# A change to a kernel

A Trainium2 kernel in Tile for eight cores. Each change is traced through the code before it is run; then its result is given, and at the end why.

## The inputs

From the reference program:

~~~python
kernel_name = 'mk_flamingo_gated_d1_seqx_r4_610644'
~~~

The reference program's inputs, by name, type and shape, before any split over the cores:

~~~text
x: bfloat16 [1, 2048, 256]
ctx_1024: bfloat16 [1, 1601, 256]
g_xattn: bfloat16 [1]
g_ffn: bfloat16 [1]
L0_xattn_Wq: bfloat16 [256, 32]
L0_xattn_bq: bfloat16 [32]
L0_xattn_Wk: bfloat16 [256, 32]
L0_xattn_bk: bfloat16 [32]
L0_xattn_Wv: bfloat16 [256, 32]
L0_xattn_bv: bfloat16 [32]
L0_xattn_Wo: bfloat16 [32, 256]
L0_xattn_bo: bfloat16 [256]
L0_ffn_router_w: bfloat16 [256, 8]
L0_ffn_router_b: bfloat16 [8]
L0_ffn_w1: bfloat16 [8, 256, 1024]
L0_ffn_b1: bfloat16 [8, 1024]
L0_ffn_w2: bfloat16 [8, 1024, 256]
L0_ffn_b2: bfloat16 [8, 256]
~~~

## The kernel

This version passes the check below.

~~~python
import concourse.bass as bass
import concourse.tile as tile
from concourse import mybir
from concourse.masks import make_identity
from concourse.kernels.custom_comms.mesh import tile_mesh_allgather_device, tile_mesh_alltoall_device
F32 = mybir.dt.float32
BF16 = mybir.dt.bfloat16
ACTF = mybir.ActivationFunctionType
ALU = mybir.AluOpType
AX = mybir.AxisListType
ENG = mybir.EngineType
S = 2048
SK = 1601
D = 256
NT = 13
E = 8
DFF = 1024
TOPK = 512
SCALE = 1.0 / (32.0 ** 0.5)
GROUPS = [list(range(8))]
NPASS = 5
def input_shard_spec():
    return {"x": (None, ("core_a", "core_b", "hbm"), None)}
def kernel(tc, ins, outs):
    nc = tc.nc
    out = outs[0]
    ins = {k: v[:] for k, v in ins.items()}
    x = ins["x"][0]
    ctx = ins["ctx_1024"][0]
    with tc.sbuf_pool(name="const", bufs=1) as cp, \
            tc.sbuf_pool(name="work", bufs=2) as wp, \
            tc.manual_schedule(engines={ENG.PE, ENG.Activation, ENG.DVE, ENG.SP}):
        body(tc, nc, ins, out, x, ctx, cp, wp)
def body(tc, nc, ins, out, x, ctx, cp, wp):
    with tc.psum_pool(name="ps_h", bufs=2) as ps_h, \
            tc.psum_pool(name="ps_o", bufs=1) as ps_o, \
            tc.psum_pool(name="ps_m", bufs=1) as ps_m:
        x_sb = cp.tile([128, 2, D], BF16, name="x_sb")
        c_sb = cp.tile([128, NT, D], BF16, name="c_sb")
        wqkv = cp.tile([128, 3, 2, 32], BF16, name="wqkv")
        brow = cp.tile([1, 2, 32], BF16, name="brow")
        bvb = cp.tile([128, 32], BF16, name="bvb")
        wo = cp.tile([33, D], BF16, name="wo")
        gl = cp.tile([128, 2], BF16, name="gl")
        wr_b = cp.tile([128, 2, E], BF16, name="wr_b")
        rb_b = cp.tile([128, E], BF16, name="rb_b")
        b1n = cp.tile([64, 128], BF16, name="b1n")
        b2 = cp.tile([E, D], BF16, name="b2")
        nc.sync.dma_start(out=x_sb[:, 0], in_=x[0:128])
        for a, b in ((0, 4), (4, 8), (8, 12)):
            nc.sync.dma_start(out=c_sb[:, a:b], in_=ctx[a * 128:b * 128].rearrange("(t p) d -> p t d", p=128))
            if a == 0:
                nc.sync.dma_start(out=x_sb[:, 1], in_=x[128:256])
        nc.sync.dma_start(out=c_sb[0:65, 12], in_=ctx[1536:1601])
        nc.scalar.dma_start(out=wqkv[:, 0], in_=ins["L0_xattn_Wq"].rearrange("(k p) c -> p k c", p=128))
        nc.scalar.dma_start(out=wqkv[:, 1], in_=ins["L0_xattn_Wk"].rearrange("(k p) c -> p k c", p=128))
        nc.scalar.dma_start(out=brow[:, 0], in_=ins["L0_xattn_bq"].unsqueeze(0))
        nc.scalar.dma_start(out=brow[:, 1], in_=ins["L0_xattn_bk"].unsqueeze(0))
        nc.scalar.dma_start(out=wqkv[:, 2], in_=ins["L0_xattn_Wv"].rearrange("(k p) c -> p k c", p=128))
        nc.scalar.dma_start(out=bvb[:], in_=ins["L0_xattn_bv"].partition_broadcast(128))
        w1 = [cp.tile([128, 2, DFF], BF16, name=f"w1_{e}") for e in range(E)]
        w2 = [cp.tile([128, 8, D], BF16, name=f"w2_{e}") for e in range(E)]
        def load_w1(e):
            nc.sync.dma_start(out=w1[e][:], in_=ins["L0_ffn_w1"][e].rearrange("(k p) f -> p k f", p=128))
        load_w1(0)
        nc.sync.dma_start(out=b1n[:], in_=ins["L0_ffn_b1"].rearrange("e (f p) -> (e f) p", p=128))
        nc.sync.dma_start(out=wo[0:32], in_=ins["L0_xattn_Wo"])
        nc.sync.dma_start(out=wo[32:33], in_=ins["L0_xattn_bo"].unsqueeze(0))
        nc.sync.dma_start(out=gl[:, 0:1], in_=ins["g_xattn"].partition_broadcast(128))
        load_w1(1)
        nc.sync.dma_start(out=gl[:, 1:2], in_=ins["g_ffn"].partition_broadcast(128))
        nc.sync.dma_start(out=wr_b[:], in_=ins["L0_ffn_router_w"].rearrange("(k p) e -> p k e", p=128))
        nc.sync.dma_start(out=rb_b[:], in_=ins["L0_ffn_router_b"].partition_broadcast(128))
        nc.sync.dma_start(out=b2[:], in_=ins["L0_ffn_b2"])
        for e in range(2, E):
            load_w1(e)
        for e in range(E):
            nc.sync.dma_start(out=w2[e][:], in_=ins["L0_ffn_w2"][e].rearrange("(f p) d -> p f d", p=128))
        idb = cp.tile([128, 128], BF16, name="idb")
        make_identity(nc, idb[:])
        warm = cp.tile([128, 1], F32, name="warm")
        nc.vector.memset(warm[:], 0.0)
        nc.scalar.activation(warm[:], warm[:], ACTF.Exp)
        wqa = cp.tile([128, 2, 2, 4, 32], BF16, name="wqa")
        nc.gpsimd.memset(wqa[:], 0.0)
        mhalf = cp.tile([128, 2], F32, name="mhalf")
        nc.gpsimd.memset(mhalf[:], -0.5)
        rows = cp.tile([1, 6, 4, 32], BF16, name="rows")
        nc.gpsimd.memset(rows[:], 0.0)
        for hh in range(4):
            nc.gpsimd.memset(rows[:, hh, :, 1 + 4 * hh:5 + 4 * hh], 1.0)
        nc.gpsimd.memset(rows[:, 5, :, 0:1], 1.0)
        ones = cp.tile([128, 128], BF16, name="ones")
        nc.gpsimd.memset(ones[:], 1.0)
        va = cp.tile([128, NT, 8, 5], BF16, name="va")
        nc.gpsimd.memset(va[:, :, :, 4:5], 1.0)
        idf = cp.tile([128, 128], F32, name="idf")
        make_identity(nc, idf[:])
        iot = cp.tile([128, NPASS, 32], F32, name="iot")
        io0 = cp.tile([128, 32], F32, name="io0")
        nc.gpsimd.iota(io0[:], [[1, 32]], base=0, channel_multiplier=0, allow_small_or_imprecise_dtypes=True)
        for i in range(NPASS):
            st = 32.0 ** -(i + 1)
            nc.gpsimd.tensor_scalar(iot[:, i], io0[:], st, -sum(32.0 ** -(k + 1) for k in range(i)), ALU.mult, ALU.add)
        ots = []
        for t in range(2):
            ot = cp.tile([33, 128], BF16, name=f"ot{t}")
            nc.gpsimd.memset(ot[32:33], 1.0)
            ots.append(ot)
        def stats(src, nm):
            st = wp.tile([128, 6], F32, name="st", tag="st")
            mv = wp.tile([128, 2], F32, name="mv", tag="mv")
            nc.vector.bn_stats(st[:], src)
            nc.vector.bn_aggr(mv[:], st[:])
            ve = wp.tile([128, 1], F32, name="ve", tag="ve")
            nc.vector.tensor_scalar(ve[:], mv[:, 1:2], 1e-5, None, ALU.add)
            rs = wp.tile([128, 1], F32, name="rs", tag="rs")
            nc.gpsimd.tensor_tensor(rs[:], ve[:], mhalf[:, 0:1], ALU.pow)
            return mv, rs
        cols = cp.tile([128, 6], F32, name="cols")
        xnt = cp.tile([128, 2, 2, 128], BF16, name="xnt")
        qbd = [cp.tile([128, 4, 128], BF16, name=f"qbd{t}") for t in range(2)]
        def qpath(t, mv, rs):
            xn = wp.tile([128, D], BF16, name="xn", tag="xn")
            nc.vector.tensor_scalar(xn[:], x_sb[:, t], mv[:, 0:1], rs[:, 0:1], ALU.subtract, ALU.mult)
            pxt = ps_m.tile([128, 2, 128], BF16, name="pxt", tag="m")
            for k in range(2):
                nc.tensor.transpose(pxt[:, k], xn[:, k * 128:(k + 1) * 128], idb[:])
            nc.vector.tensor_copy(xnt[:, t], pxt[:])
            pq = ps_m.tile([128, 128], F32, name="pq", tag="m")
            for k in range(2):
                nc.tensor.matmul(pq[:], lhsT=wqa[:, 0, k].rearrange("p g r -> p (g r)"), rhs=xnt[:, t, k], start=k == 0, stop=k == 1)
            nc.vector.scalar_tensor_tensor(
                qbd[t][:], pq[:].unsqueeze(1).to_broadcast([128, 4, 128]), cols[:, 4:5],
                cols[:, 0:4].unsqueeze(2).to_broadcast([128, 4, 128]), ALU.add, ALU.mult)
        ct = cp.tile([128, 2, NT, 128], BF16, name="ct")
        kt = cp.tile([128, NT * 128], BF16, name="kt")
        chunk = {}
        def kv_a(c):
            js = range(4 * c, min(4 * c + 4, NT))
            n = len(js)
            ptr = ps_h.tile([128, 2, 512], BF16, name="ptr", tag="h")
            for i, j in enumerate(js):
                w = 128 if j < 12 else 65
                for k in range(2):
                    nc.tensor.transpose(ptr[:, k, i * 128:i * 128 + w], c_sb[0:w, j, k * 128:(k + 1) * 128], idb[0:w, 0:w])
            w = (n - 1) * 128 + (128 if c < 3 else 65)
            ctf = ct[:].rearrange("p k t q -> p k (t q)")
            if c == 0:
                nc.vector.tensor_copy(ctf[:, 0, 0:w], ptr[:, 0, 0:w])
                nc.scalar.copy(ctf[:, 1, 0:w], ptr[:, 1, 0:w])
            else:
                nc.vector.tensor_copy(ctf[:, :, c * 512:c * 512 + w], ptr[:, :, 0:w])
            return js, n, w, ctf
        def kv_b(c, js, n, w, ctf):
            pk = ps_h.tile([128, 512], F32, name="pk", tag="h")
            for k in range(2):
                nc.tensor.matmul(pk[:, 0:w], lhsT=wqa[:, 1, k].rearrange("p g r -> p (g r)"),
                                 rhs=ctf[:, k, c * 512:c * 512 + w], start=k == 0, stop=k == 1)
            if c == 0:
                nc.scalar.activation(kt[:, c * 512:c * 512 + w], pk[:, 0:w], ACTF.Identity, bias=cols[:, 5:6])
            else:
                nc.vector.tensor_scalar(kt[:, c * 512:c * 512 + w], pk[:, 0:w], cols[:, 5:6], None, ALU.add)
            pv = ps_m.tile([128, 4, 32], F32, name="pv", tag="m")
            for i, j in enumerate(js):
                w = 128 if j < 12 else 65
                for k in range(2):
                    nc.tensor.matmul(pv[0:w, i], lhsT=ct[:, k, j, 0:w], rhs=wqkv[:, 2, k], start=k == 0, stop=k == 1)
            w = 128 if c < 3 else 65
            nc.vector.tensor_tensor(
                va[0:w, 4 * c:4 * c + n, :, 0:4],
                pv[0:w, 0:n].rearrange("p t (h d) -> p t h d", h=8),
                bvb[0:w].rearrange("p (h d) -> p h d", h=8).unsqueeze(1).to_broadcast([w, n, 8, 4]), ALU.add)
        x1 = cp.tile([128, 2, D], F32, name="x1")
        p_all = cp.tile([128, 2, E], F32, name="p_all")
        xtb = cp.tile([128, 2, 2, 128], BF16, name="xtb")
        tg = cp.tile([128, 2], F32, name="tg")
        wr = cp.tile([128, 2, E], F32, name="wr")
        rb = cp.tile([128, E], F32, name="rb")
        b1c = cp.tile([128, 64], F32, name="b1c")
        def scores(ps_s, t, j):
            w = 128 if j < 12 else 65
            s = ps_s.tile([128, 2, 512], F32, name="s", tag="s")
            for half in range(2):
                g = 32 * (2 * (j % 2) + half)
                nc.tensor.matmul(s[0:w, half], lhsT=kt[g:g + 17, j * 128:j * 128 + w],
                                 rhs=qbd[t][g:g + 17].rearrange("p h q -> p (h q)"), start=True, stop=True)
            ex = wp.tile([128, 8, 128], BF16, name="ex", tag="ex", bufs=3)
            nc.scalar.activation(ex[0:w].rearrange("p h q -> p (h q)"), s[0:w].rearrange("p a b -> p (a b)"), ACTF.Exp, scale=SCALE)
            return ex
        def av(o, ex, j):
            w = 128 if j < 12 else 65
            for h in range(8):
                nc.tensor.matmul(o[:, h], lhsT=ex[0:w, h], rhs=va[0:w, j, h], start=(j == 0 and h == 0),
                                 stop=(j == NT - 1 and h == 7), skip_group_check=True)
        def post(t, o, fill=lambda k: None):
            r = wp.tile([128, 8], F32, name="r", tag="r")
            nc.vector.reciprocal(r[:], o[:, :, 4])
            on = wp.tile([128, 8, 4], BF16, name="on", tag="on")
            nc.vector.tensor_tensor(on[:], o[:, :, 0:4], r[:].unsqueeze(2).to_broadcast([128, 8, 4]), ALU.mult)
            fill(0)
            pt = ps_m.tile([32, 128], BF16, name="pt", tag="m")
            nc.tensor.transpose(pt[:], on[:].rearrange("p h d -> p (h d)"), idb[:])
            fill(1)
            nc.vector.tensor_copy(ots[t][0:32], pt[:])
            pp = ps_m.tile([128, D], F32, name="pp", tag="m")
            nc.tensor.matmul(pp[:], lhsT=ots[t][:], rhs=wo[:], start=True, stop=True)
            fill(2)
            nc.vector.scalar_tensor_tensor(x1[:, t], pp[:], tg[:, 0:1], x_sb[:, t], ALU.mult, ALU.add)
            mv, rs = stats(x1[:, t], "p")
            fill(3)
            x2 = wp.tile([128, D], F32, name="x2", tag="x2")
            nc.vector.tensor_scalar(x2[:], x1[:, t], mv[:, 0:1], rs[:, 0:1], ALU.subtract, ALU.mult)
            px = ps_m.tile([128, 2, 128], F32, name="px", tag="m")
            for k in range(2):
                nc.tensor.transpose(px[:, k], x2[:, k * 128:(k + 1) * 128], idf[:])
            fill(4)
            xtf = wp.tile([128, 2, 128], F32, name="xtf", tag="xtf")
            nc.vector.tensor_copy(xtb[:, t], px[:])
            nc.vector.tensor_copy(xtf[:], px[:])
            pl = ps_m.tile([128, E], F32, name="pl", tag="m")
            for k in range(2):
                nc.tensor.matmul(pl[:], lhsT=xtf[:, k], rhs=wr[:, k], start=k == 0, stop=k == 1)
            fill(5)
            lg = wp.tile([128, E], F32, name="lg", tag="lg")
            nc.vector.tensor_tensor(lg[:], pl[:], rb[:], ALU.add)
            nm = wp.tile([128, 1], F32, name="nm", tag="nm")
            nc.vector.tensor_reduce(nm[:], lg[:], AX.X, ALU.max, negate=True)
            ss = wp.tile([128, 1], F32, name="ss", tag="ss")
            nc.scalar.activation(lg[:], lg[:], ACTF.Exp, bias=nm[:], accum_out=ss[:])
            fill(6)
            rr = wp.tile([128, 1], F32, name="rr", tag="rr")
            nc.vector.reciprocal(rr[:], ss[:])
            nc.vector.tensor_scalar(p_all[:, t], lg[:], rr[:], None, ALU.mult)
        h1 = {}
        def mm1(t, g, act=0):
            e, fq = divmod(g, 2)
            if fq == 0:
                h1[t, e] = cp.tile([128, 8, 128], BF16, name=f"h1_{t}_{e}")
            ht = h1[t, e]
            ph = ps_h.tile([128, 4, 128], F32, name="ph", tag="h")
            for i in range(4):
                f = fq * 4 + i
                for k in range(2):
                    nc.tensor.matmul(ph[:, i], lhsT=w1[e][:, k, f * 128:(f + 1) * 128], rhs=xtb[:, t, k], start=k == 0, stop=k == 1)
            b = b1c[:, g * 4:g * 4 + 4]
            n = 4 - act
            hu = wp.tile([128, 4, 128], BF16, name="hu", tag="hu", bufs=3)
            nc.vector.tensor_tensor(hu[:, 0:n], ph[:, 0:n], b[:, 0:n].unsqueeze(2).to_broadcast([128, n, 128]), ALU.add)
            for i in range(n, 4):
                nc.scalar.activation(ht[:, fq * 4 + i], ph[:, i], ACTF.Relu, bias=b[:, i:i + 1])
            nc.gpsimd.tensor_scalar(ht[:, fq * 4:fq * 4 + n], hu[:, 0:n], 3.0e38, 0.0, ALU.min, ALU.max)
        mv0, rs0 = stats(x_sb[:, 0], "q")
        for i in range(2):
            for par in range(2):
                nc.vector.tensor_copy(wqa[:, i, :, 2 * par:2 * par + 2, 1:17],
                                      wqkv[:, i].rearrange("p k (h c) -> p k h c", h=2))
        for i in range(2):
            for par in range(2):
                nc.vector.tensor_copy(rows[:, 4 + i, 2 * par:2 * par + 2, 1:17], brow[:, i].rearrange("o (h c) -> o h c", h=2))
        pcol = ps_o.tile([128, 6], F32, name="pcol", tag="o")
        for c in range(6):
            nc.tensor.matmul(pcol[:, c:c + 1], lhsT=rows[:, c].rearrange("o g r -> o (g r)"), rhs=ones[0:1, 0:1], start=True, stop=True)
        nc.vector.tensor_copy(cols[:], pcol[:])
        with tc.psum_pool(name="ps_s", bufs=2) as ps_s:
            qpath(0, mv0, rs0)
            ch0 = kv_a(0)
            kv_b(0, *ch0)
            exs = {}
            o0 = ps_o.tile([128, 8, 5], F32, name="o", tag="o")
            for j in range(NT):
                exs[j] = scores(ps_s, 0, j)
                c = j // 4 + 1
                if j % 4 == 0 and c < 4:
                    chunk[c] = kv_a(c)
                if j % 4 == 1 and c < 4:
                    kv_b(c, *chunk[c])
                if j == 6:
                    mv1, rs1 = stats(x_sb[:, 1], "q")
                    qpath(1, mv1, rs1)
                if j == 11:
                    nc.vector.tensor_copy(wr[:], wr_b[:])
                    nc.vector.tensor_copy(rb[:], rb_b[:])
                    pb1 = ps_m.tile([128, 64], BF16, name="pb1", tag="m")
                    nc.tensor.transpose(pb1[:], b1n[:], idb[0:64, 0:64])
                    nc.vector.tensor_copy(b1c[:], pb1[:])
                if j >= 1:
                    av(o0, exs[j - 1], j - 1)
            nc.scalar.activation(tg[:], gl[:], ACTF.Tanh)
            exs[0, 1] = scores(ps_s, 1, 0)
            av(o0, exs[NT - 1], NT - 1)
            ex1 = {0: exs[0, 1]}
            def fill_a(k):
                if k == 2:
                    ex1[1] = scores(ps_s, 1, 1)
            post(0, o0, fill_a)
            o1 = ps_o.tile([128, 8, 5], F32, name="o", tag="o")
            g = 0
            for j in range(NT):
                if j + 1 not in ex1 and j + 1 < NT:
                    ex1[j + 1] = scores(ps_s, 1, j + 1)
                if j % 2 == 0 and g < 16:
                    mm1(0, g)
                    g += 1
                av(o1, ex1[j], j)
        def fill_b(k):
            nonlocal g
            if g < 16:
                mm1(0, g, act=0)
                g += 1
        post(1, o1, fill_b)
        ev = cp.tile([128, 8, 2], F32, name="ev")
        tile_mesh_alltoall_device(tc, ev[:], p_all[:], "R p t S -> S p R t", replica_groups=GROUPS)
        lo = cp.tile([128, NPASS + 1], F32, name="lo")
        nc.vector.memset(lo[:, 0:1], 0.0)
        while g < 16:
            mm1(0, g, act=1)
            g += 1
        g = 0
        for _ in range(5):
            mm1(1, g, act=1)
            g += 1
        for i in range(NPASS):
            thr = wp.tile([128, 32], F32, name="thr", tag="thr")
            nc.vector.tensor_scalar(thr[:], iot[:, i], lo[:, i:i + 1], None, ALU.add)
            cm = wp.tile([128, 32, 16], BF16, name="cm", tag="cm")
            nc.vector.tensor_tensor(cm[:], ev[:].rearrange("p a b -> p (a b)").unsqueeze(1).to_broadcast([128, 32, 16]),
                                    thr[:].unsqueeze(2).to_broadcast([128, 32, 16]), ALU.is_ge)
            cn = wp.tile([128, 32], BF16, name="cn", tag="cn")
            with nc.allow_low_precision("counts up to 16 are exact in bf16"):
                nc.vector.tensor_reduce(cn[:], cm[:], AX.X, ALU.add)
            pc = ps_o.tile([128, 32], F32, name="pc", tag="o")
            nc.tensor.matmul(pc[:], lhsT=ones[:], rhs=cn[:], start=True, stop=True)
            if g < 16:
                mm1(1, g, act=2)
                g += 1
            ok = wp.tile([128, 32], F32, name="ok", tag="ok")
            nk = wp.tile([128, 1], F32, name="nk", tag="nk")
            nc.vector.tensor_scalar(ok[:], pc[:], float(TOPK) - 0.5, None, ALU.is_ge, ALU.add, accum_out=nk[:])
            nc.vector.scalar_tensor_tensor(lo[:, i + 1:i + 2], nk[:], 32.0 ** -(i + 1), lo[:, i:i + 1], ALU.mult, ALU.add)
        mine = cp.tile([128, 1], F32, name="mine")
        nc.vector.tensor_scalar(mine[:], lo[:, NPASS:NPASS + 1], -sum(32.0 ** -(k + 1) for k in range(NPASS)), None, ALU.add)
        tha = cp.tile([128, 8, 1], F32, name="tha")
        tile_mesh_allgather_device(tc, tha[:], mine[:], "R p f -> S p R f", replica_groups=GROUPS)
        while g < 16:
            mm1(1, g, act=1)
            g += 1
        with tc.psum_pool(name="ps_y", bufs=4, reuse_waits="tile") as ps_y:
            gt = cp.tile([128, 2, E], F32, name="gt")
            y = cp.tile([128, 2, D], BF16, name="y")
            def mm2(t, e):
                py = ps_y.tile([128, 2, D], F32, name="py", tag="y")
                for i in range(2):
                    for f in range(8):
                        nc.tensor.matmul(py[:, i], lhsT=h1[t, e + i][:, f], rhs=w2[e + i][:, f], start=f == 0, stop=f == 7)
                return py
            def gate(t, e, py):
                for i in range(2):
                    nc.vector.scalar_tensor_tensor(x1[:, t] if e + i < 7 else y[:, t], py[:, i], gt[:, t, e + i:e + i + 1], x1[:, t], ALU.mult, ALU.add)
            pys = [mm2(0, e) for e in range(0, E, 2)]
            nc.vector.tensor_tensor(gt[:], p_all[:], tha[:].rearrange("p a b -> p (b a)").unsqueeze(1).to_broadcast([128, 2, E]), ALU.is_ge)
            nc.vector.scalar_tensor_tensor(gt[:], gt[:], tg[:, 1:2], p_all[:], ALU.mult, ALU.mult)
            def bias2(t):
                pg = ps_m.tile([E, 128], F32, name="pg", tag="m")
                nc.tensor.transpose(pg[:], gt[:, t], idf[:])
                gtt = wp.tile([E, 128], BF16, name="gtt", tag="gtt")
                nc.vector.tensor_copy(gtt[:], pg[:])
                pb = ps_m.tile([128, D], F32, name="pb", tag="m")
                nc.tensor.matmul(pb[:], lhsT=gtt[:], rhs=b2[:], start=True, stop=True)
                nc.vector.tensor_tensor(x1[:, t], x1[:, t], pb[:], ALU.add)
            ya = cp.tile([128, 2, 8, D], BF16, name="ya")
            def send(t):
                tile_mesh_allgather_device(tc, ya[:, t], y[:, t], "R p d -> S p R d", replica_groups=GROUPS)
                nc.sync.dma_start(out=out[0].rearrange("(r t p) d -> t p r d", p=128, t=2)[t], in_=ya[:, t])
            bias2(0)
            for i, e in enumerate(range(0, E, 2)):
                gate(0, e, pys[i])
            send(0)
            bias2(1)
            for e in range(0, E, 2):
                gate(1, e, mm2(1, e))
            send(1)
~~~

## The check

Each version is built for the chip and then run in the instruction-level simulator with its race detector on. The run must end, and the outputs must be finite and agree with the reference within bounds. A version can fail by a data race, a semaphore race, a deadlock, NaN or inf, wrong values, a read of memory that it has not written, or a refusal by the build. The simulator fills memory that was never written with NaN and refuses most reads of bytes that still belong to an earlier tile. Tile gives a tile its slot at its first write; tiles of one tag take their slots in the order in which the code first writes them, while other ready work may be reordered; a deadlock over slots is found when the kernel is built. The race detector takes semaphore waits and drains, with what follows from them, as order. Queue order serves between TensorE's matmuls and transposes, except in the row-tile case below; on another engine it does not order a compute instruction's write after an earlier compute instruction's read, whatever the distance. It also counts as data races, when nothing orders them, two engines on one PSUM bank and 32-partition quadrant, reads included; two matmuls from different row tiles of one tiling mode into one bank and quadrant; and two Pool instructions in which different Q7 cores both read or both write the same 16 partitions, the cores being counted from each operand's start partition. A wait on an engine's compute instruction covers its earlier compute instructions. Most reads of SBUF or PSUM bytes last written under another tensor's name are refused, padding included.

## Change 1, to the kernel above

~~~diff
--- before.py
+++ after.py
@@ -19,6 +19,9 @@
 SCALE = 1.0 / (32.0 ** 0.5)
 GROUPS = [list(range(8))]
 NPASS = 5
+LOCAL = 577
+KW = [128, 128, 128, 128, 65, 128]
+KWJ = [128, 128, 128, 128, 65] + [128] * 8
 def input_shard_spec():
     return {"x": (None, ("core_a", "core_b", "hbm"), None)}
 def kernel(tc, ins, outs):
@@ -36,7 +39,7 @@
             tc.psum_pool(name="ps_o", bufs=1) as ps_o, \
             tc.psum_pool(name="ps_m", bufs=1) as ps_m:
         x_sb = cp.tile([128, 2, D], BF16, name="x_sb")
-        c_sb = cp.tile([128, NT, D], BF16, name="c_sb")
+        c_sb = cp.tile([128, 6, D], BF16, name="c_sb")
         wqkv = cp.tile([128, 3, 2, 32], BF16, name="wqkv")
         brow = cp.tile([1, 2, 32], BF16, name="brow")
         bvb = cp.tile([128, 32], BF16, name="bvb")
@@ -46,45 +49,46 @@
         rb_b = cp.tile([128, E], BF16, name="rb_b")
         b1n = cp.tile([64, 128], BF16, name="b1n")
         b2 = cp.tile([E, D], BF16, name="b2")
-        nc.sync.dma_start(out=x_sb[:, 0], in_=x[0:128])
-        for a, b in ((0, 4), (4, 8), (8, 12)):
-            nc.sync.dma_start(out=c_sb[:, a:b], in_=ctx[a * 128:b * 128].rearrange("(t p) d -> p t d", p=128))
-            if a == 0:
-                nc.sync.dma_start(out=x_sb[:, 1], in_=x[128:256])
-        nc.sync.dma_start(out=c_sb[0:65, 12], in_=ctx[1536:1601])
+        warm = cp.tile([128, 1], F32, name="warm")
+        dummy = cp.tile([128, 512], BF16, name="dummy")
+        nc.vector.memset(warm[:], 0.0)
+        nc.vector.memset(dummy[:], 0.0)
+        nc.gpsimd.dma_start(out=brow[:, 0], in_=ins["L0_xattn_bq"].unsqueeze(0))
+        nc.gpsimd.dma_start(out=brow[:, 1], in_=ins["L0_xattn_bk"].unsqueeze(0))
         nc.scalar.dma_start(out=wqkv[:, 0], in_=ins["L0_xattn_Wq"].rearrange("(k p) c -> p k c", p=128))
         nc.scalar.dma_start(out=wqkv[:, 1], in_=ins["L0_xattn_Wk"].rearrange("(k p) c -> p k c", p=128))
-        nc.scalar.dma_start(out=brow[:, 0], in_=ins["L0_xattn_bq"].unsqueeze(0))
-        nc.scalar.dma_start(out=brow[:, 1], in_=ins["L0_xattn_bk"].unsqueeze(0))
+        nc.scalar.activation(warm[:], warm[:], ACTF.Exp)
+        nc.sync.dma_start(out=x_sb[:, 0], in_=x[0:128])
+        nc.sync.dma_start(out=c_sb[:, 0:4], in_=ctx[0:512].rearrange("(t p) d -> p t d", p=128))
         nc.scalar.dma_start(out=wqkv[:, 2], in_=ins["L0_xattn_Wv"].rearrange("(k p) c -> p k c", p=128))
         nc.scalar.dma_start(out=bvb[:], in_=ins["L0_xattn_bv"].partition_broadcast(128))
+        pid = nc.sync.partition_id()
+        nc.sync.dma_start(out=c_sb[:, 5], in_=ctx[bass.ds(pid * 128 + LOCAL, 128)])
+        nc.sync.dma_start(out=c_sb[0:65, 4], in_=ctx[512:LOCAL])
+        nc.sync.dma_start(out=x_sb[:, 1], in_=x[128:256])
         w1 = [cp.tile([128, 2, DFF], BF16, name=f"w1_{e}") for e in range(E)]
         w2 = [cp.tile([128, 8, D], BF16, name=f"w2_{e}") for e in range(E)]
         def load_w1(e):
             nc.sync.dma_start(out=w1[e][:], in_=ins["L0_ffn_w1"][e].rearrange("(k p) f -> p k f", p=128))
-        load_w1(0)
         nc.sync.dma_start(out=b1n[:], in_=ins["L0_ffn_b1"].rearrange("e (f p) -> (e f) p", p=128))
         nc.sync.dma_start(out=wo[0:32], in_=ins["L0_xattn_Wo"])
         nc.sync.dma_start(out=wo[32:33], in_=ins["L0_xattn_bo"].unsqueeze(0))
         nc.sync.dma_start(out=gl[:, 0:1], in_=ins["g_xattn"].partition_broadcast(128))
-        load_w1(1)
+        load_w1(0)
         nc.sync.dma_start(out=gl[:, 1:2], in_=ins["g_ffn"].partition_broadcast(128))
         nc.sync.dma_start(out=wr_b[:], in_=ins["L0_ffn_router_w"].rearrange("(k p) e -> p k e", p=128))
         nc.sync.dma_start(out=rb_b[:], in_=ins["L0_ffn_router_b"].partition_broadcast(128))
         nc.sync.dma_start(out=b2[:], in_=ins["L0_ffn_b2"])
-        for e in range(2, E):
+        for e in range(1, E):
             load_w1(e)
         for e in range(E):
             nc.sync.dma_start(out=w2[e][:], in_=ins["L0_ffn_w2"][e].rearrange("(f p) d -> p f d", p=128))
+        mhalf = cp.tile([128, 1], F32, name="mhalf")
+        nc.gpsimd.memset(mhalf[:], -0.5)
         idb = cp.tile([128, 128], BF16, name="idb")
         make_identity(nc, idb[:])
-        warm = cp.tile([128, 1], F32, name="warm")
-        nc.vector.memset(warm[:], 0.0)
-        nc.scalar.activation(warm[:], warm[:], ACTF.Exp)
         wqa = cp.tile([128, 2, 2, 4, 32], BF16, name="wqa")
         nc.gpsimd.memset(wqa[:], 0.0)
-        mhalf = cp.tile([128, 2], F32, name="mhalf")
-        nc.gpsimd.memset(mhalf[:], -0.5)
         rows = cp.tile([1, 6, 4, 32], BF16, name="rows")
         nc.gpsimd.memset(rows[:], 0.0)
         for hh in range(4):
@@ -92,85 +96,91 @@
         nc.gpsimd.memset(rows[:, 5, :, 0:1], 1.0)
         ones = cp.tile([128, 128], BF16, name="ones")
         nc.gpsimd.memset(ones[:], 1.0)
-        va = cp.tile([128, NT, 8, 5], BF16, name="va")
+        va = cp.tile([128, 5, 8, 5], BF16, name="va")
         nc.gpsimd.memset(va[:, :, :, 4:5], 1.0)
+        kvo = cp.tile([128, 168], BF16, name="kvo")
+        nc.gpsimd.memset(kvo[:, 128:168], 1.0)
+        kvg = cp.tile([128, 8, 168], BF16, name="kvg")
         idf = cp.tile([128, 128], F32, name="idf")
-        make_identity(nc, idf[:])
         iot = cp.tile([128, NPASS, 32], F32, name="iot")
         io0 = cp.tile([128, 32], F32, name="io0")
-        nc.gpsimd.iota(io0[:], [[1, 32]], base=0, channel_multiplier=0, allow_small_or_imprecise_dtypes=True)
-        for i in range(NPASS):
-            st = 32.0 ** -(i + 1)
-            nc.gpsimd.tensor_scalar(iot[:, i], io0[:], st, -sum(32.0 ** -(k + 1) for k in range(i)), ALU.mult, ALU.add)
-        ots = []
-        for t in range(2):
-            ot = cp.tile([33, 128], BF16, name=f"ot{t}")
-            nc.gpsimd.memset(ot[32:33], 1.0)
-            ots.append(ot)
-        def stats(src, nm):
+        ots = [cp.tile([33, 128], BF16, name=f"ot{t}") for t in range(2)]
+        def late_constants():
+            make_identity(nc, idf[:])
+            nc.gpsimd.iota(io0[:], [[1, 32]], base=0, channel_multiplier=0, allow_small_or_imprecise_dtypes=True)
+            for i in range(NPASS):
+                st = 32.0 ** -(i + 1)
+                nc.gpsimd.tensor_scalar(iot[:, i], io0[:], st, -sum(32.0 ** -(k + 1) for k in range(i)), ALU.mult, ALU.add)
+            for t in range(2):
+                nc.gpsimd.memset(ots[t][32:33], 1.0)
+        def stats(src):
             st = wp.tile([128, 6], F32, name="st", tag="st")
             mv = wp.tile([128, 2], F32, name="mv", tag="mv")
             nc.vector.bn_stats(st[:], src)
             nc.vector.bn_aggr(mv[:], st[:])
-            ve = wp.tile([128, 1], F32, name="ve", tag="ve")
-            nc.vector.tensor_scalar(ve[:], mv[:, 1:2], 1e-5, None, ALU.add)
             rs = wp.tile([128, 1], F32, name="rs", tag="rs")
-            nc.gpsimd.tensor_tensor(rs[:], ve[:], mhalf[:, 0:1], ALU.pow)
+            nc.gpsimd.scalar_tensor_tensor(rs[:], mv[:, 1:2], 1e-5, mhalf[:], ALU.add, ALU.pow)
             return mv, rs
         cols = cp.tile([128, 6], F32, name="cols")
         xnt = cp.tile([128, 2, 2, 128], BF16, name="xnt")
         qbd = [cp.tile([128, 4, 128], BF16, name=f"qbd{t}") for t in range(2)]
-        def qpath(t, mv, rs):
+        def qnorm(t):
+            mv, rs = stats(x_sb[:, t])
             xn = wp.tile([128, D], BF16, name="xn", tag="xn")
             nc.vector.tensor_scalar(xn[:], x_sb[:, t], mv[:, 0:1], rs[:, 0:1], ALU.subtract, ALU.mult)
+            return xn
+        def qtr(t, xn):
             pxt = ps_m.tile([128, 2, 128], BF16, name="pxt", tag="m")
             for k in range(2):
                 nc.tensor.transpose(pxt[:, k], xn[:, k * 128:(k + 1) * 128], idb[:])
             nc.vector.tensor_copy(xnt[:, t], pxt[:])
+        def qproj(t):
             pq = ps_m.tile([128, 128], F32, name="pq", tag="m")
             for k in range(2):
                 nc.tensor.matmul(pq[:], lhsT=wqa[:, 0, k].rearrange("p g r -> p (g r)"), rhs=xnt[:, t, k], start=k == 0, stop=k == 1)
             nc.vector.scalar_tensor_tensor(
                 qbd[t][:], pq[:].unsqueeze(1).to_broadcast([128, 4, 128]), cols[:, 4:5],
                 cols[:, 0:4].unsqueeze(2).to_broadcast([128, 4, 128]), ALU.add, ALU.mult)
-        ct = cp.tile([128, 2, NT, 128], BF16, name="ct")
-        kt = cp.tile([128, NT * 128], BF16, name="kt")
-        chunk = {}
-        def kv_a(c):
-            js = range(4 * c, min(4 * c + 4, NT))
+        ct = cp.tile([128, 2, 6, 128], BF16, name="ct")
+        kt = cp.tile([128, LOCAL], BF16, name="kt")
+        ctf = ct[:].rearrange("p k t q -> p k (t q)")
+        def kv_tr(pool, tag, js, act=False):
             n = len(js)
-            ptr = ps_h.tile([128, 2, 512], BF16, name="ptr", tag="h")
+            w = sum(KW[j] for j in js)
+            ptr = pool.tile([128, 2, n * 128], BF16, name="ptr", tag=tag)
             for i, j in enumerate(js):
-                w = 128 if j < 12 else 65
                 for k in range(2):
-                    nc.tensor.transpose(ptr[:, k, i * 128:i * 128 + w], c_sb[0:w, j, k * 128:(k + 1) * 128], idb[0:w, 0:w])
-            w = (n - 1) * 128 + (128 if c < 3 else 65)
-            ctf = ct[:].rearrange("p k t q -> p k (t q)")
-            if c == 0:
-                nc.vector.tensor_copy(ctf[:, 0, 0:w], ptr[:, 0, 0:w])
-                nc.scalar.copy(ctf[:, 1, 0:w], ptr[:, 1, 0:w])
+                    nc.tensor.transpose(ptr[:, k, i * 128:i * 128 + KW[j]], c_sb[0:KW[j], j, k * 128:(k + 1) * 128], idb[0:KW[j], 0:KW[j]])
+            o = js[0] * 128
+            if act:
+                nc.vector.tensor_copy(ctf[:, 0, o:o + w], ptr[:, 0, 0:w])
+                nc.scalar.copy(ctf[:, 1, o:o + w], ptr[:, 1, 0:w])
             else:
-                nc.vector.tensor_copy(ctf[:, :, c * 512:c * 512 + w], ptr[:, :, 0:w])
-            return js, n, w, ctf
-        def kv_b(c, js, n, w, ctf):
-            pk = ps_h.tile([128, 512], F32, name="pk", tag="h")
+                nc.vector.tensor_copy(ctf[:, :, o:o + w], ptr[:, :, 0:w])
+        def kv_k(pool, tag, js, dst, act=False):
+            w = sum(KW[j] for j in js)
+            o = js[0] * 128
+            pk = pool.tile([128, w], F32, name="pk", tag=tag)
             for k in range(2):
-                nc.tensor.matmul(pk[:, 0:w], lhsT=wqa[:, 1, k].rearrange("p g r -> p (g r)"),
-                                 rhs=ctf[:, k, c * 512:c * 512 + w], start=k == 0, stop=k == 1)
-            if c == 0:
-                nc.scalar.activation(kt[:, c * 512:c * 512 + w], pk[:, 0:w], ACTF.Identity, bias=cols[:, 5:6])
+                nc.tensor.matmul(pk[:], lhsT=wqa[:, 1, k].rearrange("p g r -> p (g r)"), rhs=ctf[:, k, o:o + w], start=k == 0, stop=k == 1)
+            if act:
+                nc.scalar.activation(dst, pk[:], ACTF.Identity, bias=cols[:, 5:6])
             else:
-                nc.vector.tensor_scalar(kt[:, c * 512:c * 512 + w], pk[:, 0:w], cols[:, 5:6], None, ALU.add)
-            pv = ps_m.tile([128, 4, 32], F32, name="pv", tag="m")
+                nc.vector.tensor_scalar(dst, pk[:], cols[:, 5:6], None, ALU.add)
+        def kv_v(pool, tag, js, dst):
+            n = len(js)
+            w = KW[js[0]]
+            pv = pool.tile([128, n, 32], F32, name="pv", tag=tag)
             for i, j in enumerate(js):
-                w = 128 if j < 12 else 65
                 for k in range(2):
                     nc.tensor.matmul(pv[0:w, i], lhsT=ct[:, k, j, 0:w], rhs=wqkv[:, 2, k], start=k == 0, stop=k == 1)
-            w = 128 if c < 3 else 65
             nc.vector.tensor_tensor(
-                va[0:w, 4 * c:4 * c + n, :, 0:4],
-                pv[0:w, 0:n].rearrange("p t (h d) -> p t h d", h=8),
+                dst, pv[0:w, 0:n].rearrange("p t (h d) -> p t h d", h=8),
                 bvb[0:w].rearrange("p (h d) -> p h d", h=8).unsqueeze(1).to_broadcast([w, n, 8, 4]), ALU.add)
+        def ktile(j):
+            return kt[:, j * 128:j * 128 + KWJ[j]] if j < 5 else kvg[:, j - 5, 0:128]
+        def vtile(j, h):
+            return va[0:KWJ[j], j, h] if j < 5 else kvg[:, j - 5, 128 + 5 * h:133 + 5 * h]
         x1 = cp.tile([128, 2, D], F32, name="x1")
         p_all = cp.tile([128, 2, E], F32, name="p_all")
         xtb = cp.tile([128, 2, 2, 128], BF16, name="xtb")
@@ -179,61 +189,62 @@
         rb = cp.tile([128, E], F32, name="rb")
         b1c = cp.tile([128, 64], F32, name="b1c")
         def scores(ps_s, t, j):
-            w = 128 if j < 12 else 65
+            w = KWJ[j]
             s = ps_s.tile([128, 2, 512], F32, name="s", tag="s")
             for half in range(2):
                 g = 32 * (2 * (j % 2) + half)
-                nc.tensor.matmul(s[0:w, half], lhsT=kt[g:g + 17, j * 128:j * 128 + w],
+                nc.tensor.matmul(s[0:w, half], lhsT=ktile(j)[g:g + 17],
                                  rhs=qbd[t][g:g + 17].rearrange("p h q -> p (h q)"), start=True, stop=True)
             ex = wp.tile([128, 8, 128], BF16, name="ex", tag="ex", bufs=3)
             nc.scalar.activation(ex[0:w].rearrange("p h q -> p (h q)"), s[0:w].rearrange("p a b -> p (a b)"), ACTF.Exp, scale=SCALE)
             return ex
         def av(o, ex, j):
-            w = 128 if j < 12 else 65
+            w = KWJ[j]
             for h in range(8):
-                nc.tensor.matmul(o[:, h], lhsT=ex[0:w, h], rhs=va[0:w, j, h], start=(j == 0 and h == 0),
+                nc.tensor.matmul(o[:, h], lhsT=ex[0:w, h], rhs=vtile(j, h), start=(j == 0 and h == 0),
                                  stop=(j == NT - 1 and h == 7), skip_group_check=True)
-        def post(t, o, fill=lambda k: None):
+        def post(t, o):
             r = wp.tile([128, 8], F32, name="r", tag="r")
             nc.vector.reciprocal(r[:], o[:, :, 4])
             on = wp.tile([128, 8, 4], BF16, name="on", tag="on")
             nc.vector.tensor_tensor(on[:], o[:, :, 0:4], r[:].unsqueeze(2).to_broadcast([128, 8, 4]), ALU.mult)
-            fill(0)
+            yield
             pt = ps_m.tile([32, 128], BF16, name="pt", tag="m")
             nc.tensor.transpose(pt[:], on[:].rearrange("p h d -> p (h d)"), idb[:])
-            fill(1)
             nc.vector.tensor_copy(ots[t][0:32], pt[:])
+            yield
             pp = ps_m.tile([128, D], F32, name="pp", tag="m")
             nc.tensor.matmul(pp[:], lhsT=ots[t][:], rhs=wo[:], start=True, stop=True)
-            fill(2)
             nc.vector.scalar_tensor_tensor(x1[:, t], pp[:], tg[:, 0:1], x_sb[:, t], ALU.mult, ALU.add)
-            mv, rs = stats(x1[:, t], "p")
-            fill(3)
+            mv, rs = stats(x1[:, t])
             x2 = wp.tile([128, D], F32, name="x2", tag="x2")
             nc.vector.tensor_scalar(x2[:], x1[:, t], mv[:, 0:1], rs[:, 0:1], ALU.subtract, ALU.mult)
+            yield
             px = ps_m.tile([128, 2, 128], F32, name="px", tag="m")
             for k in range(2):
                 nc.tensor.transpose(px[:, k], x2[:, k * 128:(k + 1) * 128], idf[:])
-            fill(4)
             xtf = wp.tile([128, 2, 128], F32, name="xtf", tag="xtf")
             nc.vector.tensor_copy(xtb[:, t], px[:])
             nc.vector.tensor_copy(xtf[:], px[:])
+            yield
             pl = ps_m.tile([128, E], F32, name="pl", tag="m")
             for k in range(2):
                 nc.tensor.matmul(pl[:], lhsT=xtf[:, k], rhs=wr[:, k], start=k == 0, stop=k == 1)
-            fill(5)
             lg = wp.tile([128, E], F32, name="lg", tag="lg")
             nc.vector.tensor_tensor(lg[:], pl[:], rb[:], ALU.add)
             nm = wp.tile([128, 1], F32, name="nm", tag="nm")
             nc.vector.tensor_reduce(nm[:], lg[:], AX.X, ALU.max, negate=True)
             ss = wp.tile([128, 1], F32, name="ss", tag="ss")
             nc.scalar.activation(lg[:], lg[:], ACTF.Exp, bias=nm[:], accum_out=ss[:])
-            fill(6)
             rr = wp.tile([128, 1], F32, name="rr", tag="rr")
             nc.vector.reciprocal(rr[:], ss[:])
             nc.vector.tensor_scalar(p_all[:, t], lg[:], rr[:], None, ALU.mult)
         h1 = {}
-        def mm1(t, g, act=0):
+        todo1 = [(t, g) for t in range(2) for g in range(16)]
+        def mm1(eng):
+            if not todo1:
+                return
+            t, g = todo1.pop(0)
             e, fq = divmod(g, 2)
             if fq == 0:
                 h1[t, e] = cp.tile([128, 8, 128], BF16, name=f"h1_{t}_{e}")
@@ -244,110 +255,87 @@
                 for k in range(2):
                     nc.tensor.matmul(ph[:, i], lhsT=w1[e][:, k, f * 128:(f + 1) * 128], rhs=xtb[:, t, k], start=k == 0, stop=k == 1)
             b = b1c[:, g * 4:g * 4 + 4]
-            n = 4 - act
-            hu = wp.tile([128, 4, 128], BF16, name="hu", tag="hu", bufs=3)
-            nc.vector.tensor_tensor(hu[:, 0:n], ph[:, 0:n], b[:, 0:n].unsqueeze(2).to_broadcast([128, n, 128]), ALU.add)
-            for i in range(n, 4):
-                nc.scalar.activation(ht[:, fq * 4 + i], ph[:, i], ACTF.Relu, bias=b[:, i:i + 1])
-            nc.gpsimd.tensor_scalar(ht[:, fq * 4:fq * 4 + n], hu[:, 0:n], 3.0e38, 0.0, ALU.min, ALU.max)
-        mv0, rs0 = stats(x_sb[:, 0], "q")
+            if eng == "v":
+                hu = wp.tile([128, 4, 128], BF16, name="hu", tag="hu", bufs=2)
+                nc.vector.tensor_tensor(hu[:], ph[:], b[:].unsqueeze(2).to_broadcast([128, 4, 128]), ALU.add)
+                nc.vector.tensor_scalar(ht[:, fq * 4:fq * 4 + 4], hu[:], 0.0, None, ALU.max)
+            else:
+                for i in range(4):
+                    nc.scalar.activation(ht[:, fq * 4 + i], ph[:, i], ACTF.Relu, bias=b[:, i:i + 1])
         for i in range(2):
             for par in range(2):
                 nc.vector.tensor_copy(wqa[:, i, :, 2 * par:2 * par + 2, 1:17],
                                       wqkv[:, i].rearrange("p k (h c) -> p k h c", h=2))
+        xn0 = qnorm(0)
         for i in range(2):
             for par in range(2):
                 nc.vector.tensor_copy(rows[:, 4 + i, 2 * par:2 * par + 2, 1:17], brow[:, i].rearrange("o (h c) -> o h c", h=2))
-        pcol = ps_o.tile([128, 6], F32, name="pcol", tag="o")
-        for c in range(6):
-            nc.tensor.matmul(pcol[:, c:c + 1], lhsT=rows[:, c].rearrange("o g r -> o (g r)"), rhs=ones[0:1, 0:1], start=True, stop=True)
-        nc.vector.tensor_copy(cols[:], pcol[:])
         with tc.psum_pool(name="ps_s", bufs=2) as ps_s:
-            qpath(0, mv0, rs0)
-            ch0 = kv_a(0)
-            kv_b(0, *ch0)
+            pd = ps_s.tile([128, 512], F32, name="pd", tag="s")
+            for i in range(9):
+                nc.tensor.matmul(pd[:], lhsT=dummy[:, 0:128], rhs=dummy[:], start=True, stop=True)
+            loc = list(range(4))
+            kv_tr(ps_h, "h", loc, act=True)
+            pcol = ps_o.tile([128, 6], F32, name="pcol", tag="o")
+            for c in range(6):
+                nc.tensor.matmul(pcol[:, c:c + 1], lhsT=rows[:, c].rearrange("o g r -> o (g r)"), rhs=ones[0:1, 0:1], start=True, stop=True)
+            nc.vector.tensor_copy(cols[:], pcol[:])
+            qtr(0, xn0)
+            kv_k(ps_h, "h", loc, kt[:, 0:512], act=True)
+            qproj(0)
+            kv_tr(ps_h, "h", [5])
+            kv_k(ps_h, "h", [5], kvo[:, 0:128])
+            kv_v(ps_o, "o", [5], kvo[:, 128:168].rearrange("p (t h d) -> p t h d", t=1, h=8)[:, :, :, 0:4])
+            tile_mesh_allgather_device(tc, kvg[:], kvo[:], "R p f -> S p R f", replica_groups=GROUPS)
+            late_constants()
+            o = {}
             exs = {}
-            o0 = ps_o.tile([128, 8, 5], F32, name="o", tag="o")
-            for j in range(NT):
-                exs[j] = scores(ps_s, 0, j)
-                c = j // 4 + 1
-                if j % 4 == 0 and c < 4:
-                    chunk[c] = kv_a(c)
-                if j % 4 == 1 and c < 4:
-                    kv_b(c, *chunk[c])
-                if j == 6:
-                    mv1, rs1 = stats(x_sb[:, 1], "q")
-                    qpath(1, mv1, rs1)
-                if j == 11:
+            seq = [(t, j) for t in range(2) for j in range(NT)]
+            exs[0] = scores(ps_s, 0, 0)
+            kv_v(ps_m, "m", loc, va[:, 0:4, :, 0:4])
+            pend = {}
+            gen = None
+            for n, (t, j) in enumerate(seq):
+                if n + 1 < len(seq):
+                    exs[n + 1] = scores(ps_s, *seq[n + 1])
+                if j == 0:
+                    o[t] = ps_o.tile([128, 8, 5], F32, name="o", tag="o")
+                av(o[t], exs.pop(n), j)
+                if n == 0:
+                    kv_tr(ps_h, "h", [4])
+                if n == 1:
+                    kv_k(ps_h, "h", [4], kt[:, 512:LOCAL])
+                    kv_v(ps_m, "m", [4], va[0:65, 4:5, :, 0:4])
+                    xn1 = qnorm(1)
+                if n == 5:
+                    qtr(1, xn1)
+                if n == 6:
+                    qproj(1)
+                if n == 8:
                     nc.vector.tensor_copy(wr[:], wr_b[:])
                     nc.vector.tensor_copy(rb[:], rb_b[:])
                     pb1 = ps_m.tile([128, 64], BF16, name="pb1", tag="m")
                     nc.tensor.transpose(pb1[:], b1n[:], idb[0:64, 0:64])
                     nc.vector.tensor_copy(b1c[:], pb1[:])
-                if j >= 1:
-                    av(o0, exs[j - 1], j - 1)
-            nc.scalar.activation(tg[:], gl[:], ACTF.Tanh)
-            exs[0, 1] = scores(ps_s, 1, 0)
-            av(o0, exs[NT - 1], NT - 1)
-            ex1 = {0: exs[0, 1]}
-            def fill_a(k):
-                if k == 2:
-                    ex1[1] = scores(ps_s, 1, 1)
-            post(0, o0, fill_a)
-            o1 = ps_o.tile([128, 8, 5], F32, name="o", tag="o")
-            g = 0
-            for j in range(NT):
-                if j + 1 not in ex1 and j + 1 < NT:
-                    ex1[j + 1] = scores(ps_s, 1, j + 1)
-                if j % 2 == 0 and g < 16:
-                    mm1(0, g)
-                    g += 1
-                av(o1, ex1[j], j)
-        def fill_b(k):
-            nonlocal g
-            if g < 16:
-                mm1(0, g, act=0)
-                g += 1
-        post(1, o1, fill_b)
-        ev = cp.tile([128, 8, 2], F32, name="ev")
-        tile_mesh_alltoall_device(tc, ev[:], p_all[:], "R p t S -> S p R t", replica_groups=GROUPS)
-        lo = cp.tile([128, NPASS + 1], F32, name="lo")
-        nc.vector.memset(lo[:, 0:1], 0.0)
-        while g < 16:
-            mm1(0, g, act=1)
-            g += 1
-        g = 0
-        for _ in range(5):
-            mm1(1, g, act=1)
-            g += 1
-        for i in range(NPASS):
-            thr = wp.tile([128, 32], F32, name="thr", tag="thr")
-            nc.vector.tensor_scalar(thr[:], iot[:, i], lo[:, i:i + 1], None, ALU.add)
-            cm = wp.tile([128, 32, 16], BF16, name="cm", tag="cm")
-            nc.vector.tensor_tensor(cm[:], ev[:].rearrange("p a b -> p (a b)").unsqueeze(1).to_broadcast([128, 32, 16]),
-                                    thr[:].unsqueeze(2).to_broadcast([128, 32, 16]), ALU.is_ge)
-            cn = wp.tile([128, 32], BF16, name="cn", tag="cn")
-            with nc.allow_low_precision("counts up to 16 are exact in bf16"):
-                nc.vector.tensor_reduce(cn[:], cm[:], AX.X, ALU.add)
-            pc = ps_o.tile([128, 32], F32, name="pc", tag="o")
-            nc.tensor.matmul(pc[:], lhsT=ones[:], rhs=cn[:], start=True, stop=True)
-            if g < 16:
-                mm1(1, g, act=2)
-                g += 1
-            ok = wp.tile([128, 32], F32, name="ok", tag="ok")
-            nk = wp.tile([128, 1], F32, name="nk", tag="nk")
-            nc.vector.tensor_scalar(ok[:], pc[:], float(TOPK) - 0.5, None, ALU.is_ge, ALU.add, accum_out=nk[:])
-            nc.vector.scalar_tensor_tensor(lo[:, i + 1:i + 2], nk[:], 32.0 ** -(i + 1), lo[:, i:i + 1], ALU.mult, ALU.add)
-        mine = cp.tile([128, 1], F32, name="mine")
-        nc.vector.tensor_scalar(mine[:], lo[:, NPASS:NPASS + 1], -sum(32.0 ** -(k + 1) for k in range(NPASS)), None, ALU.add)
-        tha = cp.tile([128, 8, 1], F32, name="tha")
-        tile_mesh_allgather_device(tc, tha[:], mine[:], "R p f -> S p R f", replica_groups=GROUPS)
-        while g < 16:
-            mm1(1, g, act=1)
-            g += 1
+                if n == 9:
+                    nc.scalar.activation(tg[:], gl[:], ACTF.Tanh)
+                if n == 12:
+                    gen = post(0, o[0])
+                    next(gen)
+                if n in (13, 14, 17, 18):
+                    next(gen, None)
+                if n >= 18 and n % 2 == 0:
+                    mm1("v")
+            for k, _ in enumerate(post(1, o[1])):
+                for _ in range((1, 1, 3, 1)[k]):
+                    mm1("av"[len(todo1) % 2])
+            ev = cp.tile([128, 8, 2], F32, name="ev")
+            tile_mesh_alltoall_device(tc, ev[:], p_all[:], "R p t S -> S p R t", replica_groups=GROUPS)
+            mm1("v")
+            mm1("a")
+        gt = cp.tile([128, 2, E], F32, name="gt")
+        y = cp.tile([128, 2, D], BF16, name="y")
         with tc.psum_pool(name="ps_y", bufs=4, reuse_waits="tile") as ps_y:
-            gt = cp.tile([128, 2, E], F32, name="gt")
-            y = cp.tile([128, 2, D], BF16, name="y")
             def mm2(t, e):
                 py = ps_y.tile([128, 2, D], F32, name="py", tag="y")
                 for i in range(2):
@@ -357,7 +345,41 @@
             def gate(t, e, py):
                 for i in range(2):
                     nc.vector.scalar_tensor_tensor(x1[:, t] if e + i < 7 else y[:, t], py[:, i], gt[:, t, e + i:e + i + 1], x1[:, t], ALU.mult, ALU.add)
-            pys = [mm2(0, e) for e in range(0, E, 2)]
+            pys = []
+            def some(n):
+                for _ in range(n):
+                    if len(todo1) > 16:
+                        mm1("av"[len(todo1) % 2])
+                    elif len(pys) < 4:
+                        pys.append(mm2(0, 2 * len(pys)))
+                        mm1("a")
+                    else:
+                        mm1("av"[len(todo1) % 2])
+            lo = cp.tile([128, NPASS + 1], F32, name="lo")
+            nc.vector.memset(lo[:, 0:1], 0.0)
+            some(4)
+            for i in range(NPASS):
+                thr = wp.tile([128, 32], F32, name="thr", tag="thr")
+                nc.vector.tensor_scalar(thr[:], iot[:, i], lo[:, i:i + 1], None, ALU.add)
+                cm = wp.tile([128, 32, 16], BF16, name="cm", tag="cm")
+                nc.vector.tensor_tensor(cm[:], ev[:].rearrange("p a b -> p (a b)").unsqueeze(1).to_broadcast([128, 32, 16]),
+                                        thr[:].unsqueeze(2).to_broadcast([128, 32, 16]), ALU.is_ge)
+                cn = wp.tile([128, 32], BF16, name="cn", tag="cn")
+                with nc.allow_low_precision("counts up to 16 are exact in bf16"):
+                    nc.vector.tensor_reduce(cn[:], cm[:], AX.X, ALU.add)
+                pc = ps_o.tile([128, 32], F32, name="pc", tag="o")
+                some(3)
+                nc.tensor.matmul(pc[:], lhsT=ones[:], rhs=cn[:], start=True, stop=True)
+                ok = wp.tile([128, 32], F32, name="ok", tag="ok")
+                nk = wp.tile([128, 1], F32, name="nk", tag="nk")
+                nc.vector.tensor_scalar(ok[:], pc[:], float(TOPK) - 0.5, None, ALU.is_ge, ALU.add, accum_out=nk[:])
+                nc.vector.scalar_tensor_tensor(lo[:, i + 1:i + 2], nk[:], 32.0 ** -(i + 1), lo[:, i:i + 1], ALU.mult, ALU.add)
+            mine = cp.tile([128, 1], F32, name="mine")
+            nc.vector.tensor_scalar(mine[:], lo[:, NPASS:NPASS + 1], -sum(32.0 ** -(k + 1) for k in range(NPASS)), None, ALU.add)
+            tha = cp.tile([128, 8, 1], F32, name="tha")
+            tile_mesh_allgather_device(tc, tha[:], mine[:], "R p f -> S p R f", replica_groups=GROUPS)
+            while todo1 or len(pys) < 4:
+                some(1)
             nc.vector.tensor_tensor(gt[:], p_all[:], tha[:].rearrange("p a b -> p (b a)").unsqueeze(1).to_broadcast([128, 2, E]), ALU.is_ge)
             nc.vector.scalar_tensor_tensor(gt[:], gt[:], tg[:, 1:2], p_all[:], ALU.mult, ALU.mult)
             def bias2(t):
@@ -372,11 +394,14 @@
             def send(t):
                 tile_mesh_allgather_device(tc, ya[:, t], y[:, t], "R p d -> S p R d", replica_groups=GROUPS)
                 nc.sync.dma_start(out=out[0].rearrange("(r t p) d -> t p r d", p=128, t=2)[t], in_=ya[:, t])
-            bias2(0)
             for i, e in enumerate(range(0, E, 2)):
+                if i == 0:
+                    bias2(0)
                 gate(0, e, pys[i])
             send(0)
-            bias2(1)
-            for e in range(0, E, 2):
-                gate(1, e, mm2(1, e))
+            for i, e in enumerate(range(0, E, 2)):
+                py = mm2(1, e)
+                if i == 0:
+                    bias2(1)
+                gate(1, e, py)
             send(1)
~~~

### Trace

1. The hunks, in order:
 - Constants: `LOCAL`, `KW`, `KWJ`. `c_sb` shrinks to 6 key tiles.
 - Loads: `brow` moves to the Pool queue. `c_sb[:, 5]` is loaded at `pid * 128 + LOCAL`, `c_sb[0:65, 4]` from `ctx[512:LOCAL]`. New `warm`/`dummy` memsets.
 - Constants on Pool: `mhalf` becomes [128,1]; `kvo`, `kvg` are new; `idf`, `iot`, `ots` are filled in `late_constants`.
 - `stats`: one Pool `scalar_tensor_tensor` with add, pow.
 - Query path is split into `qnorm`, `qtr`, `qproj`; K/V path into `kv_tr`, `kv_k`, `kv_v` with a pool and tag argument.
 - `scores`/`av` read through `ktile`, `vtile`. `post` becomes a generator. `mm1` takes its work from `todo1`, on DVE or ACT.
 - Main loop: `pd` warm-up in tag "s", one gather of `kvo`, one loop over 26 (t, j) pairs, `alltoall` inside the `ps_s` scope.
 - Tail: `ps_y` opens before the threshold passes; `some` mixes `mm1` and `mm2`; `bias2` moves.

2. Key coverage. Are all 1601 keys used once? Local tiles are 4×128 + 65 = 577 = `LOCAL`. Core pid loads rows 577+128·pid to 705+128·pid; pid 7 ends at 577+896+128 = 1601, in bounds. The eight gathered tiles hold 1024 keys, and 577+1024 = 1601. Softmax sums do not depend on key order, so any rank order serves, provided K and V travel together; both are in one `kvo` row set. Coverage is exact.

3. `kvo` layout. `kv_k(..., [5], kvo[:, 0:128])` writes K channels on 128 partitions, keys on columns. `kv_v` writes `kvo[:, 128:168]` viewed as (1, 8, 5), columns 0:4, keys on partitions; the fifth stays 1.0 from the memset. Does `vtile` match? `128 + 5 * h:133 + 5 * h` is head h with its ones column; h=7 ends at 168. `ktile(j)[g:g+17]` keeps the group offsets, g up to 96, ending at 113. All 168 columns are written before the gather; `kvg` is written by the gather before j=5 reads it.

4. Unwritten bytes. `ct` slot 4 gets columns 512 to 577 only; `kv_k` for [4] reads `ctf[:, k, 512:577]`, `kv_v` reads `ct[:, k, 4, 0:65]`. `kt` has 577 columns, the last tile is 65 wide. `va[0:65, 4]` is read at `KWJ[4]` = 65. `kv_tr` for [5] writes 640:768 of 768. Scores for j=4 are issued at n=3, after the n=1 `kv_k` and `kv_v`. `exs[0]` follows `kv_k(loc)` and `qproj(0)`; `va[:, 0:4]` is written before `av` at n=0. Every range read is a range written.

5. PSUM space. `ps_h` 2, `ps_o` 1, `ps_m` 1, `ps_s` 2 tiles of two banks: 8. Later `ps_y` takes 4 tiles of 2·256·4 = 2 KiB in the place of `ps_s`. `ptr` is 2·512·2 = 2 KiB. Eight banks, as needed.

6. Slot cycles. Does some tile's last reader come after the write that needs its slot?
 - "o": `pcol` (copied), `pv` (added into `kvo`), o[0], o[1], then `pc`. At n=12 `next(gen)` issues both reads of o[0] before `av` at n=13 first writes o[1]. The first segment of `post(1)` reads o[1] before `pc`.
 - "m": pxt, pq, pv, pv, pxt, pq, pb1, then pt, pp, px, pl in each `post`, then pg, pb in each `bias2`; each is read before the next is written in the code.
 - "s": `pd`, then s0, s1; each `s` has its Exp in the same call. `ex` has three slots with two live.
 - "h": each writer is followed by its copy.
 - "y": `some` stops at four `pys`; `mm2(1, 0)` follows the gates on all four.
 Program order never needs a later instruction; no cycle.

7. `post` as generator. Four yields; `next` at 12, 13, 14, 17, 18 gives five segments, the last ended by the default `None`. `xtb[:, 0]` is written at 17 and `mm1` starts at 18. `tg` (n=9) precedes its use at 14; `wr`, `b1c` (n=8) precede 18. `idf` from `late_constants` is issued long before the `px` transposes. `post(1)` runs to exhaustion under `enumerate`, so `p_all[:, 1]` is written before the alltoall.

8. `todo1` count. 32 items; n=18, 20, 22, 24 take 4, leaving 28; the four yields take 1+1+3+1 = 6, leaving 22; two more leave 20. `some(4)` leaves 16: all t=0 items are issued, so `mm2(0, e)` finds every `h1[0, e]`. The 15 calls in the passes issue four `mm2` and 15 `mm1`, leaving 1; the `while` takes it. All `h1[1, e]` exist before `mm2(1, e)`. Does t=1 start before `xtb[:, 1]`? Items 17 onward come only after `post(1)`. The count closes.

9. Bank collisions and row tiles. The act branch of `kv_tr` has DVE and ACT read one `ptr` bank; Tile's bank tracking serializes two engines in one tensor. In `mm1` one engine reads each `ph`. `scores` halves use two row tiles in two banks. Slot reuse, for example n=11 (rows 64, 96) then n=13 (rows 0, 32), has the Exp of n=11 between. `pd` (128 rows) is followed in its slot by s1 (32-row tiles): another tiling mode, and scores needs `qbd[0]`, whose DVE chain follows PE transposes issued after `pd`. The Trainium skill on TensorE states that matmuls complete in program order, so `pd` has finished by then.

10. Engine legality. Pool reads `mv`, `mhalf` and writes `rs`, all SBUF, so the skill's PSUM bar for GpSimd is met. Is add with pow accepted in one `scalar_tensor_tensor` there? Pow as a `tensor_tensor` ran on Pool before; the Trainium skill does not say for the fused form. The result (var + 1e-5)^-0.5 is the same. The DVE form of relu, `max` with 0.0, is an ordinary `tensor_scalar`, from SBUF `hu`. DVE ops with `pq`, `pp`, `py` take one PSUM tensor each.

11. Ordering of moved DMA. `brow` is now SWDGE; its readers on DVE are traced dependencies. `c_sb[:, 5]` uses a register offset only on the DRAM side; the SBUF destination is static, so its reader is tracked. The gather helper's inner lines are not printed. Its destination `kvg` has no earlier user, and the call has the form of the `tha` gather with wider rows.

12. Pool overlap. `ots[t][32:33]` memsets start at partition 32 and go to separate tiles from the full-height writes around them; `rows` starts at 0. The order among `iot` writes and the memsets is as before, and the first `stats` pow no longer follows them in the code.

13. Weighing. No certain fault appears. The riskiest new access is the attention read of `kvg`: closed by full writing of `kvo` and the traced output of the gather. Remaining doubt lies in the unseen helper, the sync-engine partition id under manual scheduling and the fused Pool pow. The forecast is a pass.

Verdict before the run: it passes the check (chance of passing: 75 in 100).

### Result

The version was refused by the build.

~~~text
ValueError: I-230: Engine Pool is invalid for TensorScalarPtr instruction. Must be DVE. A scalar_tensor_tensor runs only on the Vector engine (DVE), and the compiler refuses the program. Use nc.vector.scalar_tensor_tensor
~~~

## Trying a fix

The build refuses a `scalar_tensor_tensor` placed on Pool: the message names it a TensorScalarPtr instruction, valid only on DVE. The one such call in the version is in `stats`, `nc.gpsimd.scalar_tensor_tensor(rs[:], mv[:, 1:2], 1e-5, mhalf[:], ALU.add, ALU.pow)`, which the change put in place of a DVE add into `ve` and a Pool `tensor_tensor` pow. Step 10 asked whether the fused form is accepted and left it open. A repair has to form (var + 1e-5)^-0.5 from instructions that their engines accept. Moving the fused call to DVE, as the message proposes, would need pow there, which no printed line has run. The earlier pair built and passed, and it fits the narrowed `mhalf`. All other `scalar_tensor_tensor` calls are already on `nc.vector`.

~~~diff
--- before.py
+++ after.py
@@ -120,5 +120,7 @@
             nc.vector.bn_aggr(mv[:], st[:])
             rs = wp.tile([128, 1], F32, name="rs", tag="rs")
-            nc.gpsimd.scalar_tensor_tensor(rs[:], mv[:, 1:2], 1e-5, mhalf[:], ALU.add, ALU.pow)
+            ve = wp.tile([128, 1], F32, name="ve", tag="ve")
+            nc.vector.tensor_scalar(ve[:], mv[:, 1:2], 1e-5, None, ALU.add)
+            nc.gpsimd.tensor_tensor(rs[:], ve[:], mhalf[:], ALU.pow)
             return mv, rs
         cols = cp.tile([128, 6], F32, name="cols")
~~~

Both instructions stood in the passing kernel with operands of the same shapes, so the refusal should go. The tag `ve` adds two small SBUF slots, and each `ve` is read by the pow that directly follows it, so no slot cycle arises. The remaining risk is a fault that the build had not reached: the register-offset load with `pid`, the wider gather into `kvg`, or a slot order in the new loop. None shows in the code, so a pass is likelier. Chance of passing: 73 in 100.

The patched version passed the check.

The run confirms that the refusal is gone and that the rest of the change passes the check as one program; no hunk was tested alone, and the patched version was not run on a chip. The patch cures the fault and adds no order beyond the data's own. It gives up the fusion in `stats`, keeping the narrowed `mhalf`; no other printed line needs the same mending.

## Why change 1 failed

The rule that decides the case is that a `scalar_tensor_tensor` runs only on the Vector engine; it comes from the build's message. The operands do not enter into it: `rs`, `mv` and `mhalf` all lie in SBUF, so the bar on Pool touching PSUM is not what is met. Before the change, in `stats`, the add ran on the Vector engine and Pool had only a `tensor_tensor`, which it accepts.

On a chip. The build refuses this version, so no program exists and nothing reaches a chip.

The trace in hindsight. Step 10 went wrong. It asked "Is add with pow accepted in one `scalar_tensor_tensor` there?" and left that unanswered, with only the PSUM bar, the earlier `tensor_tensor` pow and the equal result in its favour. Pow in a Pool `tensor_tensor` says nothing of another instruction on that engine. In the kernel before the change every `scalar_tensor_tensor` is on `nc.vector`, and `stats` spent a separate `ve` step before its Pool pow; both pointed at the engine as the open question. Step 13 then named the `kvg` read as riskiest and kept the fused pow only among the remaining doubts. Apart from the cause, step 1 lists the `warm` memset as new; the kernel before the change has it, and the change only moves it.

Two steps that held bear on the rest of the change. Step 8 is right that "Items 17 onward come only after `post(1)`": only 10 items, 4 + 6, are popped by the end of `post(1)`, and the two calls after the alltoall make 12. Step 9 rightly calls DVE and ACT on one `ptr` safe through tracking; the patched version keeps those lines and passes.

To carry over. When a change fuses two instructions into a different one on the same engine, check that the engine accepts that instruction at all, not only that its operands lie in memory the engine can reach. A `scalar_tensor_tensor` belongs on the Vector engine.
